# A change to a kernel

A Trainium2 kernel in raw Bass for eight cores. Each change is traced through the code before it is run; then its result is given, and at the end why.

## The inputs

From the reference program:

~~~python
kernel_name = 'mk_recurrent_d1_jaxref_1024_8783a4'
~~~

The reference program's inputs, by name, type and shape, before any split over the cores:

~~~text
L0_attn_x: float32 [8, 4096, 1024]
L0_attn_decay_logit: float32 [1024]
L0_attn_W: float32 [1024, 1024]
L0_attn_b: float32 [1024]
L0_attn_conv_w: float32 [1024, 1, 5]
L0_attn_conv_b: float32 [1024]
L0_ffn_cn_w1: float32 [1024, 1024]
L0_ffn_cn_b1: float32 [1024]
L0_ffn_cn_w2: float32 [1024, 512]
L0_ffn_cn_b2: float32 [512]
L0_ffn_cn_w3: float32 [512, 256]
L0_ffn_cn_b3: float32 [256]
L0_ffn_cn_w4: float32 [256, 1]
L0_ffn_cn_b4: float32 [1]
L0_ffn_gc_w1: float32 [1024, 512]
L0_ffn_gc_b1: float32 [512]
L0_ffn_gc_w2: float32 [512, 256]
L0_ffn_gc_b2: float32 [256]
L0_ffn_gc_w3: float32 [256, 1]
L0_ffn_gc_b3: float32 [1]
L0_ffn_adaptive_range: float32 [1]
~~~

## The kernel

This version passes the check below. Parts that the changes do not touch are left out, as marked.

~~~python
import numpy as np
from contextlib import ExitStack
import concourse.bass as bass
import concourse.mybir as mybir
from concourse.bass_utils import run_bass_kernel_spmd
F32 = mybir.dt.float32
BF16 = mybir.dt.bfloat16
AF = mybir.ActivationFunctionType
ALU = mybir.AluOpType
AX = mybir.AxisListType
P = 128
D = 1024
NCH = D // P
T = 4096
TT = 256
NT = T // TT
NB = T // P
EPS = 1e-5
N_CORES = 8
GROUPS = [(0,), (1,), (2, 3), (4, 5), (6, 7), (8, 9), (10, 11), (12, 13), (14,), (15,)]
def group_of(i):
    return [i in g for g in GROUPS].index(True)
SV_DL = 0
SV_BATT = 8
SV_CONVB = 16
# ... lines 26 to 30 left out
SV_CW = 44
SV_W4 = 84
SV_G3 = 86
SV = 88
def build_nc():
    nc = bass.Bass("TRN2", target_bir_lowering=False)
    xt = nc.dram_tensor("x_t", [NT, P, NCH * TT], F32, kind="ExternalInput").ap()
    xr_h = nc.dram_tensor("x_n", [NT, P, 2 * D], F32, kind="ExternalInput").ap()
    wts_h = nc.dram_tensor("w_ret_t", [4, P, 2 * D], F32, kind="ExternalInput").ap()
    w1_h = nc.dram_tensor("cn_w1", [P, NCH, D], F32, kind="ExternalInput").ap()
    w2_h = nc.dram_tensor("cn_w2", [P, NCH, 512], F32, kind="ExternalInput").ap()
    w3_h = nc.dram_tensor("cn_w3", [P, 4, 256], F32, kind="ExternalInput").ap()
    g1_h = nc.dram_tensor("gc_w1", [P, NCH, 512], F32, kind="ExternalInput").ap()
    g2_h = nc.dram_tensor("gc_w2", [P, 4, 256], F32, kind="ExternalInput").ap()
    sv_h = nc.dram_tensor("svec", [P, SV], F32, kind="ExternalInput").ap()
    sr_h = nc.dram_tensor("srow", [1, 4], F32, kind="ExternalInput").ap()
    yt = nc.dram_tensor("y_t", [NT, P, NCH * TT], F32, kind="ExternalOutput").ap()
    scr = nc.dram_tensor("scr_stats", [NB * 2 * P], F32, kind="Internal").ap()
    uses = [0] * 8
    slot = {}
    held = [None] * 8
    def place(key, bank):
        slot[key] = (bank, uses[bank], held[bank])
        uses[bank] += 1
        held[bank] = key
    held[6] = ("z", 0)
    held[7] = ("z", 1)
    place(("mr", 0), 4)
    place(("mr", 1), 5)
    for j in range(4):
        place(("u", 0, j), (2 * j) % 6)
        place(("v", 0, j), (2 * j + 1) % 6)
    place(("l2", 0, 0, 0), 2)
    place(("l2", 0, 0, 1), 3)
    place(("l3", 0, 0), 4)
    place(("l4", 0, 0), 5)
    for d in range(4):
        place(("a", 0, d), d)
    place("gz", 4)
    place("g1", 5)
    place("g2", 6)
    place("g3", 7)
    for k in range(NT):
        if k > 0:
            place(("a", k, 0), 0)
            place(("a", k, 1), 1)
            place(("a", k, 2), 5)
            place(("a", k, 3), 6)
        place(("l2", k, 1, 0), 2)
        place(("l2", k, 1, 1), 3)
        place(("l3", k, 1), 4)
        place(("l4", k, 1), 7)
        if k + 1 < NT:
            for j in range(4):
                place(("u", k + 1, j), 2 * j)
                place(("v", k + 1, j), 2 * j + 1)
        place(("l2", k, 2, 0), 0)
        place(("l2", k, 2, 1), 1)
        if k + 1 < NT:
            place(("l2", k + 1, 0, 0), 2)
            place(("l2", k + 1, 0, 1), 3)
        place(("l3", k, 2), 4)
        if k + 1 < NT:
            place(("l3", k + 1, 0), 5)
        place(("l4", k, 2), 6)
        if k + 1 < NT:
            place(("l4", k + 1, 0), 7)
    with ExitStack() as ctx:
        e_ = ctx.enter_context
        def sb(name, shape, dt):
            return e_(nc.sbuf_tensor(name, shape, dt))
        def sem(name):
            return e_(nc.semaphore(name))
        wtsb = sb("wtsb", [P, NCH, D], BF16)
# ... lines 105 to 123 left out
        ones_f = sb("ones_f", [P, P], F32)
# ... lines 125 to 129 left out
        stat = sb("stat", [P, NB, 2], F32)
# ... lines 131 to 133 left out
        MR = sb("MR", [P, 512], F32)
# ... lines 135 to 139 left out
        Vs = sb("Vs", [P, NCH, TT], F32)
        h1 = [sb(f"h1_{i}", [P, NCH, TT], BF16) for i in range(2)]
        h2 = [sb(f"h2_{i}", [P, 4, TT], BF16) for i in range(2)]
        h3 = [sb(f"h3_{i}", [P, 2, TT], BF16) for i in range(2)]
# ... lines 144 to 149 left out
        be3 = sb("be3", [P, TT], F32)
        sv_ = [sb(f"sret{i}", [P, NCH * TT], F32) for i in range(2)]
        Zb = sb("Zb", [P, NCH * TT], F32)
        Gb = sb("Gb", [P, NCH * TT], F32)
        xr = [sb(f"xr{i}", [P, NCH * TT], F32) for i in range(2)]
        pb = [e_(nc.psum_tensor(f"pb{i}", [P, 512], F32)) for i in range(8)]
        gw1b = pre[:].rearrange("p a b t -> p (a b t)").bitcast(BF16).rearrange("p (c m) -> p c m", c=NCH)
        ring = [xr[0], xr[1], Zb, Gb, xn[2]]
        z_row = scanb[0:1].rearrange("p c t -> p (c t)")
        spread = scanb[:].rearrange("p c t -> p (c t)")
        ident = Us[:, 0, 0:P]
        def ct(t):
            return t[:].rearrange("p (c t) -> p c t", c=NCH)
        def bl(t):
            return t[:].rearrange("p (b f) -> p b f", b=2)
        s_small = sem("s_small")
        s_w1 = sem("s_w1")
        s_w2 = sem("s_w2")
        s_w3 = sem("s_w3")
        s_g1 = sem("s_g1")
        s_g2 = sem("s_g2")
        s_wst = [sem(f"s_wst{i}") for i in range(2)]
        s_rl = [sem(f"s_rl{i}") for i in range(5)]
        s_x = [sem(f"s_x{i}") for i in range(3)]
        s_mr = sem("s_mr")
        s_scr = sem("s_scr")
        s_xr = [sem(f"s_xr{i}") for i in range(2)]
        s_out = [sem(f"s_out{i}") for i in range(2)]
        s_full = [sem(f"s_full{i}") for i in range(8)]
        s_at = sem("s_at")
        s_set = sem("s_set")
        s_diag = sem("s_diag")
        s_wc = sem("s_wc")
        s_w1n = sem("s_w1n")
        s_id = sem("s_id")
        s_ag = sem("s_ag")
        s_ve = sem("s_ve")
        s_sq = sem("s_sq")
        s_r = sem("s_r")
        s_mrT = sem("s_mrT")
        s_spread = sem("s_spread")
        s_z = sem("s_z")
        s_bn = sem("s_bn")
        s_gd = sem("s_gd")
        s_ga = sem("s_ga")
        s_ln1 = sem("s_ln1")
        s_xn = sem("s_xn")
        s_cast = sem("s_cast")
        s_halo = sem("s_halo")
# ... lines 199 to 217 left out
        def emptied(key):
# ... lines 219 to 223 left out
            if kind == "z":
                return s_gd, 1
            if kind == "mr":
                return s_xn, k + 1
            if kind == "u":
                return s_ku, 4 * k + key[2] + 1
            if kind == "v":
                return s_uv, 4 * k + key[2] + 1
            if kind == "l2":
                return s_h2[key[2]], 4 * k + 2 * key[3] + 2
            if kind == "l3":
                return s_h3[key[2]], 2 * k + 2
            if kind == "l4":
                return s_tk[key[2]], k + 1
            return s_ev, 4 * k + key[2] + 1
        @block.sync
        def _(sync):
            sync.dma_start(out=svec[:], in_=sv_h).then_inc(s_small, 16)
            sync.dma_start(out=srb[:], in_=sr_h.broadcast_to([P, 4])).then_inc(s_small, 16)
            def ring_load(i):
                if i >= 5:
                    sync.wait_ge(s_z, i - 4)
                sync.dma_start(out=ring[i % 5][:], in_=xr_h[i]).then_inc(s_rl[i % 5], 16)
            def x_load(k):
                sync.dma_start(out=xn[k % 3][:], in_=xt[k]).then_inc(s_x[k % 3], 16)
            def w_load(i):
                if i >= 2:
                    sync.wait_ge(s_wc, i - 1)
                sync.dma_start(out=sv_[i % 2][:], in_=wts_h[i]).then_inc(s_wst[i % 2], 16)
            def mr_load(k):
                if k >= 3:
                    sync.wait_ge(s_xn, k)
                sync.wait_ge(s_scr, 128)
                sync.dma_start(out=MR[:], in_=scr[k * 512:(k + 1) * 512].partition_broadcast(P)).then_inc(s_mr, 16)
            ring_load(0)
            x_load(0)
            ring_load(1)
            ring_load(2)
            x_load(1)
            ring_load(3)
            ring_load(4)
            w_load(0)
            w_load(1)
            for i in range(5, 10):
                ring_load(i)
            w_load(2)
            ring_load(10)
            ring_load(11)
            w_load(3)
            for i in range(12, NT):
                ring_load(i)
            for h in range(2):
                sync.wait_ge(s_mrT, h + 1)
                dst = scr[h * 4096:(h + 1) * 4096].rearrange("(j i q) -> i j q", i=4, q=32)
                for i in range(4):
                    sync.dma_start(out=dst[i], in_=mrT[h][32 * i:32 * i + 32, :]).then_inc(s_scr, 16)
            for k in range(NT + 1):
                if k + 2 < NT:
                    if k == 0:
                        sync.wait_ge(s_z, 15)
                    else:
                        sync.wait_ge(s_out3, k)
                    x_load(k + 2)
                    mr_load(k + 2)
                if k < NT:
                    if k < 2:
                        sync.wait_ge(s_z, NT)
                    else:
                        sync.wait_ge(s_out[k % 2], 16 * (k // 2))
                    sync.dma_start(out=xr[k % 2][:], in_=xt[k]).then_inc(s_xr[k % 2], 16)
                if k >= 1:
                    sync.wait_ge(s_fin, k)
                    sync.dma_start(out=yt[k - 1], in_=xr[(k - 1) % 2][:]).then_inc(s_out[(k - 1) % 2], 16)
            sync.wait_ge(s_out[0], 16 * (NT // 2))
            sync.wait_ge(s_out[1], 16 * (NT // 2))
        @block.gpsimd
        def _(pool):
# ... lines 301 to 306 left out
            for i in range(40):
                d = pool.affine_select(
# ... lines 309 to 311 left out
                    base=0, channel_multiplier=-1)
            d.then_inc(s_diag, 1)
            def halo(k):
                if k + 1 < NT:
                    pool.wait_ge(s_xn, k + 2)
                    pool.tensor_copy(out=xnb[k % 2][:, :, TT + 2:TT + 4], in_=ct(xn[(k + 1) % 3])[:, :, 0:2])
                    if k >= 1:
                        pool.wait_ge(s_ev, 4 * k)
                    pool.tensor_copy(out=xnb[(k + 1) % 2][:, :, 0:2],
                                     in_=ct(xn[k % 3])[:, :, TT - 2:TT]).then_inc(s_halo, 1)
                else:
                    pool.wait_ge(s_ev, 4 * (k - 1))
                    pool.memset(xnb[k % 2][:, :, TT + 2:TT + 4], 0.0).then_inc(s_halo, 1)
            pool.memset(xnb[0][:, :, 0:2], 0.0)
            pool.wait_ge(s_r, 2)
            pool.dma_start(out=w2b[:], in_=w2_h).then_inc(s_w2, 16)
            pool.dma_start(out=w3b[:], in_=w3_h).then_inc(s_w3, 16)
            halo(0)
            pool.wait_ge(s_r, 4)
            pool.dma_start(out=gw1b, in_=g1_h).then_inc(s_g1, 16)
            pool.dma_start(out=gw2b[:], in_=g2_h).then_inc(s_g2, 16)
# ... lines 333 to 335 left out
        def _(act):
            act.wait_ge(s_small, 32)
            act.activation(out=a_t[:], in_=svec[:, SV_DL:SV_DL + 8], func=AF.Tanh, scale=0.5).then_inc(s_at, 1)
            def filled(key):
                b, before, _ = slot[key]
                act.wait_ge(s_full[b], before + 1)
                return pb[b]
            def root(g):
                a, b = 2 * GROUPS[g][0], 2 * GROUPS[g][-1] + 2
                act.wait_ge(s_ve, g + 1)
                act.activation(out=sd[:, a:b], in_=sd[:, a:b], func=AF.Sqrt).then_inc(s_sq, 1)
            def cast_x(k):
                act.wait_ge(s_xn, k + 1)
                act.activation(out=xnb[k % 2][:, :, 2:TT + 2], in_=ct(xn[k % 3]), func=AF.Copy).then_inc(s_cast, 1)
            def cast_scan(k):
                act.wait_ge(s_scan, k + 1)
                act.activation(out=svb[:], in_=scanb[:], func=AF.Copy).then_inc(s_sv, 1)
            def gelu_u(k, j):
                bank = filled(("u", k, j))
                for m in (0, 1):
                    act.activation(out=h1[1][:, 2 * j + m, :], in_=bank[:, m * TT:(m + 1) * TT], func=AF.Gelu,
                                   bias=svec[:, SV_B1 + 2 * j + m:SV_B1 + 2 * j + m + 1]).then_inc(s_h1[0], 1)
            def keep_uv(k, j):
                bank = filled(("u", k, j))
                if k >= 1:
                    act.wait_ge(s_pre, 8 * (k - 1) + 4 + j + 1)
                act.activation(out=Us[:, 2 * j:2 * j + 2, :], in_=bank[:].rearrange("p (c t) -> p c t", c=2),
                               func=AF.Copy).then_inc(s_ku, 1)
                bank = filled(("v", k, j))
                act.activation(out=Vs[:, 2 * j:2 * j + 2, :], in_=bank[:].rearrange("p (c t) -> p c t", c=2),
                               func=AF.Copy).then_inc(s_uv, 1)
            def gelu_pre(k, c, j):
                n = 8 * k + 4 * (c - 1) + j
                act.wait_ge(s_pre, n + 1)
                for m in (0, 1):
                    act.activation(out=h1[0][:, 2 * j + m, :], in_=pre[:, n % 4, m, :], func=AF.Gelu,
                                   bias=svec[:, SV_B1 + 2 * j + m:SV_B1 + 2 * j + m + 1]).then_inc(s_h1[c], 1)
            def gelu2(k, c, d):
                bank = filled(("l2", k, c, d))
                for m in (0, 1):
                    e = 2 * d + m
                    act.activation(out=h2[c == 0][:, e, :], in_=bank[:, m * TT:(m + 1) * TT], func=AF.Gelu,
                                   bias=svec[:, SV_B2 + e:SV_B2 + e + 1]).then_inc(s_h2[c], 1)
            def gelu3(k, c):
                bank = filled(("l3", k, c))
                for m in (0, 1):
                    act.activation(out=h3[c == 0][:, m, :], in_=bank[:, m * TT:(m + 1) * TT], func=AF.Gelu,
                                   bias=svec[:, SV_B3 + m:SV_B3 + m + 1]).then_inc(s_h3[c], 1)
            def tanh_k(k, c):
                bank = filled(("l4", k, c))
                act.activation(out=tk[c][:], in_=bank[:, 0:TT], func=AF.Tanh, scale=0.5,
                               bias=half_b[:, 0:1]).then_inc(s_tk[c], 1)
            def evict(k, d):
                bank = filled(("a", k, d))
                if d == 0 and k >= 2:
                    act.wait_ge(s_fin, k - 1)
                for m in (0, 1):
                    e = 2 * d + m
                    a = act.activation(out=ct(sv_[k % 2])[:, e, :], in_=bank[:, m * TT:(m + 1) * TT],
                                       func=AF.Identity, bias=bsum[:, e:e + 1])
                a.then_inc(s_ev, 1)
            def tanh_out(k):
                act.wait_ge(s_out3, k + 1)
                if k >= 1:
                    act.wait_ge(s_fin, k)
                act.activation(out=Gb[:], in_=Zb[:], func=AF.Silu).then_inc(s_tg, 1)
            act.wait_ge(s_set, 1)
            root(0)
            root(1)
            cast_x(0)
            root(2)
            for j in range(4):
                gelu_u(0, j)
                keep_uv(0, j)
                if j == 1:
                    root(3)
            root(4)
            cast_x(1)
            cast_scan(0)
            gelu2(0, 0, 0)
            gelu2(0, 0, 1)
            gelu3(0, 0)
            tanh_k(0, 0)
            for g in range(5, 10):
                root(g)
            evict(0, 0)
            evict(0, 1)
            bank = filled("g1")
            for m in range(4):
                a = act.activation(out=gch1b[:, m:m + 1], in_=bank[:, m:m + 1], func=AF.Gelu,
                                   bias=svec[:, SV_GB1 + m:SV_GB1 + m + 1])
            a.then_inc(s_ga, 1)
            evict(0, 2)
            bank = filled("g2")
            for m in range(2):
                a = act.activation(out=gch2b[:, m:m + 1], in_=bank[:, m:m + 1], func=AF.Gelu,
                                   bias=svec[:, SV_GB2 + m:SV_GB2 + m + 1])
            a.then_inc(s_ga, 1)
            evict(0, 3)
            bank = filled("g3")
            act.activation(out=tgf[:, 0:1], in_=bank[:, 0:1], func=AF.Tanh, scale=0.5,
                           bias=half_b[:, 1:2]).then_inc(s_ga, 1)
            for k in range(NT):
                gelu_pre(k, 1, 0)
                if k >= 1:
                    evict(k, 0)
                gelu_pre(k, 1, 1)
                if k >= 1:
                    evict(k, 1)
                gelu_pre(k, 1, 2)
                gelu_pre(k, 1, 3)
                if k >= 1:
                    evict(k, 2)
                    if k + 1 < NT:
                        cast_x(k + 1)
                gelu2(k, 1, 0)
                gelu2(k, 1, 1)
                gelu3(k, 1)
                if k >= 1:
                    evict(k, 3)
                tanh_k(k, 1)
                if k >= 1:
                    tanh_out(k - 1)
                for j in range(4):
                    if k + 1 < NT:
                        gelu_u(k + 1, j)
# ... lines 462 to 479 left out
        def _(dve):
# ... lines 481 to 487 left out
            for cc in range(2):
                dve.tensor_copy(out=w4b[:, cc, :], in_=svec[:, SV_W4 + cc:SV_W4 + cc + 1].broadcast_to([P, P]))
                dve.tensor_copy(out=gw3b[:, cc, :], in_=svec[:, SV_G3 + cc:SV_G3 + cc + 1].broadcast_to([P, P]))
            dve.memset(ones_f[:], 1.0)
            dve.memset(carry[:], 0.0).then_inc(s_set, 1)
            dve.wait_ge(s_set, 1)
            def stats(g):
                for i in GROUPS[g]:
                    dve.wait_ge(s_rl[i % 5], 16 * (i // 5 + 1))
                    for b in range(2):
                        for h in range(2):
                            n = dve.bn_stats(out=bnst[:, 2 * (i % 2) + b, h, :],
                                             in_=bl(ring[i % 5])[:, b, h * 512:(h + 1) * 512])
                n.then_inc(s_bn, 1)
                dve.wait_ge(s_bn, g + 1)
                for i in GROUPS[g]:
                    for b in range(2):
                        n = dve.bn_aggr(out=stat[:, 2 * i + b, :], in_=bnst[:, 2 * (i % 2) + b, :, :])
                n.then_inc(s_ag, 1)
                dve.wait_ge(s_ag, g + 1)
                a, b = 2 * GROUPS[g][0], 2 * GROUPS[g][-1] + 2
                dve.tensor_scalar(out=sd[:, a:b], in0=stat[:, a:b, 1], scalar1=float(EPS),
                                  scalar2=None, op0=ALU.add).then_inc(s_ve, 1)
            def inverse(g):
                a, b = 2 * GROUPS[g][0], 2 * GROUPS[g][-1] + 2
                dve.wait_ge(s_sq, g + 1)
                dve.reciprocal(out=stat[:, a:b, 1], in_=sd[:, a:b]).then_inc(s_r, 1)
            def turn(h):
                dve.wait_ge(s_r, group_of(8 * h + 7) + 1)
                dve.transpose(out=mrT[h][:],
                              in_=stat[:, 16 * h:16 * h + 16, :].rearrange("p b s -> p (b s)")).then_inc(s_mrT, 1)
            def spread_out(k):
                dve.wait_ge(s_id, 2)
                dve.wait_ge(s_r, group_of(k) + 1)
                for b in range(2):
                    for s in range(2):
                        n = 4 * k + 2 * b + s
                        i = dve.tensor_scalar(out=spread[:, n * P:(n + 1) * P], in0=ident,
                                              scalar1=stat[:, 2 * k + b, s:s + 1], scalar2=None, op0=ALU.mult)
                i.then_inc(s_spread, 1)
            def normalise(k):
                x4 = xn[k % 3][:].rearrange("p (c b q) -> p c b q", c=NCH, b=2)
                if k < 2:
                    dve.wait_ge(s_full[4 + k], slot[("mr", k)][1] + 1)
                    mr4 = pb[4 + k][:].rearrange("p (b s q) -> p b s q", b=2, s=2)
                else:
                    dve.wait_ge(s_mr, 16 * (k - 1))
                    mr4 = MR[:].rearrange("p (b s q) -> p b s q", b=2, s=2)
                dve.wait_ge(s_x[k % 3], 16 * (k // 3 + 1))
                dve.tensor_sub(out=x4, in0=x4,
                               in1=mr4[:, :, 0, :].unsqueeze(1).broadcast_to([P, NCH, 2, P])).then_inc(s_ln1, 1)
                dve.wait_ge(s_ln1, k + 1)
                dve.tensor_mul(out=x4, in0=x4,
                               in1=mr4[:, :, 1, :].unsqueeze(1).broadcast_to([P, NCH, 2, P])).then_inc(s_xn, 1)
            def scan(k):
                dve.wait_ge(s_xn, max(k + 1, 2))
                if k >= 1:
                    dve.wait_ge(s_sv, k)
                    dve.wait_ge(s_car, k)
                for c in range(NCH):
                    s = dve.tensor_tensor_scan(
                        out=scanb[:, c, :], data0=a_s[:, c:c + 1].broadcast_to([P, TT]),
                        data1=ct(xn[k % 3])[:, c, :], initial=carry[:, c:c + 1], op0=ALU.mult, op1=ALU.add)
                s.then_inc(s_scan, 1)
                dve.wait_ge(s_scan, k + 1)
                dve.tensor_copy(out=carry[:], in_=scanb[:, :, TT - 1]).then_inc(s_car, 1)
            def scale_w(i):
                dve.wait_ge(s_wst[i % 2], 16 * (i // 2 + 1))
                for b in range(2):
                    c = 2 * i + b
                    w = dve.tensor_scalar(out=wtsb[:, c, :], in0=bl(sv_[i % 2])[:, b, :],
                                          scalar1=oma[:, c:c + 1], scalar2=None, op0=ALU.mult)
                w.then_inc(s_wc, 1)
            n_kd = [0]
            def settle(inst):
                inst.then_inc(s_kd, 1)
                n_kd[0] += 1
                dve.wait_ge(s_kd, n_kd[0])
            def pair(t):
                return t[:].unsqueeze(1).broadcast_to([P, 2, TT])
            def whole(t):
                return t[:].unsqueeze(1).broadcast_to([P, NCH, TT])
            def coupling(c):
                return dve.tensor_scalar(out=tk[c][:], in0=tk[c][:], scalar1=c1col[:], scalar2=c0col[:],
                                         op0=ALU.mult, op1=ALU.add)
            def cycle1(k):
                dve.wait_ge(s_tk[0], k + 1)
                settle(coupling(0))
                def mul(j):
                    n = 8 * k + j
                    dve.wait_ge(s_uv, 4 * k + j + 1)
                    if k >= 1:
                        dve.wait_ge(s_h1[2], 8 * (k - 1) + 2 * j + 2)
                    dve.tensor_mul(out=pre[:, n % 4, :, :], in0=pair(tk[0]),
                                   in1=Vs[:, 2 * j:2 * j + 2, :]).then_inc(s_pm, 1)
                def add(j):
                    n = 8 * k + j
                    dve.wait_ge(s_pm, n + 1)
                    dve.tensor_add(out=pre[:, n % 4, :, :], in0=pre[:, n % 4, :, :],
                                   in1=Us[:, 2 * j:2 * j + 2, :]).then_inc(s_pre, 1)
# ... lines 588 to 592 left out
            def cycle2(k):
# ... lines 594 to 599 left out
                def mul(j):
                    n = 8 * k + 4 + j
                    dve.wait_ge(s_h1[1], 8 * k + 2 * j + 2)
                    dve.tensor_mul(out=pre[:, n % 4, :, :], in0=pair(al2), in1=Us[:, 2 * j:2 * j + 2, :])
                    dve.tensor_mul(out=Vs[:, 2 * j:2 * j + 2, :], in0=pair(be2),
                                   in1=Vs[:, 2 * j:2 * j + 2, :]).then_inc(s_pm, 1)
                def add(j):
                    n = 8 * k + 4 + j
                    dve.wait_ge(s_pm, n + 1)
                    dve.tensor_add(out=pre[:, n % 4, :, :], in0=pre[:, n % 4, :, :],
                                   in1=Vs[:, 2 * j:2 * j + 2, :]).then_inc(s_pre, 1)
# ... lines 611 to 615 left out
            def rotate(k):
# ... lines 617 to 622 left out
                settle(dve.tensor_add(out=be3[:], in0=be2[:], in1=kt[1][:]))
                dve.tensor_mul(out=ct(Zb), in0=whole(al3), in1=ct(x))
                dve.wait_ge(s_halo, k + 1)
                dve.wait_ge(s_cast, k + 1)
                dve.tensor_mul(out=ct(x), in0=whole(be3), in1=ct(x)).then_inc(s_zm, 1)
                dve.wait_ge(s_zm, k + 1)
                dve.tensor_add(out=ct(Zb)[:, 0:2, :], in0=ct(Zb)[:, 0:2, :], in1=ct(x)[:, 4:6, :])
                dve.tensor_sub(out=ct(Zb)[:, 2:4, :], in0=ct(Zb)[:, 2:4, :], in1=ct(x)[:, 6:8, :])
                dve.tensor_sub(out=ct(Zb)[:, 4:6, :], in0=ct(Zb)[:, 4:6, :], in1=ct(x)[:, 0:2, :])
                dve.tensor_add(out=ct(Zb)[:, 6:8, :], in0=ct(Zb)[:, 6:8, :],
                               in1=ct(x)[:, 2:4, :]).then_inc(s_out3, 1)
            def finish(k):
                dve.wait_ge(s_tg, k + 1)
                dve.wait_ge(s_ev, 4 * k + 4)
                dve.tensor_mul(out=Gb[:], in0=Gb[:], in1=sv_[k % 2][:]).then_inc(s_f2, 1)
                dve.wait_ge(s_f2, k + 1)
                dve.wait_ge(s_xr[k % 2], 16 * (k // 2 + 1))
                dve.tensor_add(out=xr[k % 2][:], in0=Gb[:], in1=xr[k % 2][:]).then_inc(s_fin, 1)
            stats(0)
            inverse(0)
            spread_out(0)
            stats(1)
            inverse(1)
            spread_out(1)
            normalise(0)
            dve.wait_ge(s_w1, 16)
            dve.tensor_scalar(out=w1n[:], in0=w1b[:, 2:6, :], scalar1=-1.0, scalar2=None,
                              op0=ALU.mult).then_inc(s_w1n, 1)
            stats(2)
            inverse(2)
            normalise(1)
            scan(0)
            stats(3)
            inverse(3)
            scale_w(0)
            scale_w(1)
            stats(4)
            inverse(4)
            turn(0)
            stats(5)
            inverse(5)
            scale_w(2)
            stats(6)
            inverse(6)
            scale_w(3)
            for g in range(7, 10):
                stats(g)
                inverse(g)
            turn(1)
            dve.wait_ge(s_r, len(GROUPS))
            settle(dve.tensor_mul(out=rm[:], in0=stat[:, :, 0], in1=stat[:, :, 1]))
            dve.reduce_sum(out=rmsum[:], in_=rm[:], axis=AX.X)
            dve.wait_ge(s_sv, 1)
            dve.wait_ge(s_car, 1)
            dve.wait_ge(s_z, NT)
            for h in range(2):
                i = dve.tensor_copy(out=z_row[:, h * 512:(h + 1) * 512], in_=pb[6 + h][0:1, :])
            i.then_inc(s_gd, 1)
            dve.wait_ge(s_full[4], slot["gz"][1] + 1)
            dve.tensor_scalar(out=gcvb[:], in0=pb[4][:, 0:8], scalar1=pb[4][:, 8:9], scalar2=float(1.0 / T),
                              op0=ALU.subtract, op1=ALU.mult).then_inc(s_gd, 1)
            dve.wait_ge(s_ga, 3)
            settle(dve.tensor_mul(out=tgf[:, 1:2], in0=tgf[:, 0:1], in1=srb[:, 2:3]))
            dve.tensor_scalar(out=c0col[:], in0=tgf[:, 1:2], scalar1=0.7, scalar2=0.1, op0=ALU.mult, op1=ALU.add)
            settle(dve.tensor_scalar(out=c1col[:], in0=srb[:, 2:3], scalar1=0.3, scalar2=None, op0=ALU.mult))
            for k in range(NT):
                cycle1(k)
                if k >= 1:
                    rotate(k - 1)
                cycle2(k)
                if k + 1 < NT:
                    scan(k + 1)
                if k + 2 < NT:
                    normalise(k + 2)
                if k >= 1:
                    finish(k - 1)
# ... lines 699 to 701 left out
        def _(pe):
            def empty(key):
                b, _, before = slot[key]
                if before is not None:
                    pe.wait_ge(*emptied(before))
                return pb[b], s_full[b]
            def z_sum(i):
                pe.wait_ge(s_r, group_of(i) + 1)
                for b in range(2):
                    for h in range(2):
                        n = 2 * i + b
                        m = pe.matmul(out=pb[6 + h][0:1, :], lhsT=stat[:, n, 1:2],
                                      rhs=bl(ring[i % 5])[:, b, h * 512:(h + 1) * 512],
                                      start=(n == 0), stop=(n == NB - 1))
                m.then_inc(s_z, 1)
            def spread_rows(k):
                bank, full = empty(("mr", k))
                pe.wait_ge(s_spread, k + 1)
                for n in range(4):
                    i = pe.matmul(out=bank[:, n * P:(n + 1) * P], lhsT=ones_f[:],
                                  rhs=spread[:, (4 * k + n) * P:(4 * k + n + 1) * P], start=True, stop=True)
                i.then_inc(full, 1)
            def u_net(k, j):
                bank, full = empty(("u", k, j))
                x = xnb[k % 2]
                for m in (0, 1):
                    e = slice((2 * j + m) * P, (2 * j + m + 1) * P)
                    for cc in range(NCH):
                        i = pe.matmul(out=bank[:, m * TT:(m + 1) * TT], lhsT=w1b[:, cc, e],
                                      rhs=x[:, cc, 2:TT + 2], start=(cc == 0), stop=(cc == NCH - 1))
                i.then_inc(full, 1)
            def v_net(k, j):
                bank, full = empty(("v", k, j))
                x = xnb[k % 2]
                for m in (0, 1):
                    e = slice((2 * j + m) * P, (2 * j + m + 1) * P)
                    parts = [(w1b[:, 0, e], 4), (w1b[:, 1, e], 5), (w1n[:, 0, e], 6), (w1n[:, 1, e], 7),
                             (w1n[:, 2, e], 0), (w1n[:, 3, e], 1), (w1b[:, 6, e], 2), (w1b[:, 7, e], 3)]
                    for n, (w, cc) in enumerate(parts):
                        i = pe.matmul(out=bank[:, m * TT:(m + 1) * TT], lhsT=w, rhs=x[:, cc, 2:TT + 2],
                                      start=(n == 0), stop=(n == NCH - 1))
                i.then_inc(full, 1)
            def layer2(k, c):
                for d in range(2):
                    bank, full = empty(("l2", k, c, d))
                    for m in (0, 1):
                        e = 2 * d + m
                        for cc in range(NCH):
                            if e == 0 and cc % 2 == 0:
                                pe.wait_ge(s_h1[c], 8 * k + cc + 2)
                            i = pe.matmul(out=bank[:, m * TT:(m + 1) * TT], lhsT=w2b[:, cc, e * P:(e + 1) * P],
                                          rhs=h1[c == 0][:, cc, :], start=(cc == 0), stop=(cc == NCH - 1))
                    i.then_inc(full, 1)
            def layer3(k, c):
                bank, full = empty(("l3", k, c))
                for m in (0, 1):
                    for cc in range(4):
                        if m == 0 and cc % 2 == 0:
                            pe.wait_ge(s_h2[c], 4 * k + cc + 2)
                        i = pe.matmul(out=bank[:, m * TT:(m + 1) * TT], lhsT=w3b[:, cc, m * P:(m + 1) * P],
                                      rhs=h2[c == 0][:, cc, :], start=(cc == 0), stop=(cc == 3))
                i.then_inc(full, 1)
            def layer4(k, c):
                bank, full = empty(("l4", k, c))
                for cc in range(2):
                    pe.wait_ge(s_h3[c], 2 * k + cc + 1)
                    i = pe.matmul(out=bank[:, 0:TT], lhsT=w4b[:, cc, :], rhs=h3[c == 0][:, cc, :],
                                  start=(cc == 0), stop=(cc == 1))
                i.then_inc(full, 1)
            def attention(k, e):
                key = ("a", k, e // 2)
                bank, full = empty(key) if e % 2 == 0 else (pb[slot[key][0]], s_full[slot[key][0]])
                if e == 0:
                    pe.wait_ge(s_sv, k + 1)
                    pe.wait_ge(s_halo, k + 1)
                o = bank[:, (e % 2) * TT:(e % 2 + 1) * TT]
                for c in range(NCH):
                    pe.matmul(out=o, lhsT=wtsb[:, c, e * P:(e + 1) * P], rhs=svb[:, c, :],
                              start=(c == 0), stop=False)
                for t in range(5):
                    i = pe.matmul(out=o, lhsT=diag[:, e * 5 + t, :], rhs=xnb[k % 2][:, e, t:t + TT],
                                  start=False, stop=(t == 4))
                if e % 2 == 1:
                    i.then_inc(full, 1)
            pe.wait_ge(s_set, 1)
            spread_rows(0)
            z_sum(0)
            spread_rows(1)
            z_sum(1)
            z_sum(2)
            pe.wait_ge(s_w1, 16)
            pe.wait_ge(s_w1n, 1)
            pe.wait_ge(s_cast, 1)
            u_net(0, 0)
            v_net(0, 0)
            u_net(0, 1)
            v_net(0, 1)
            z_sum(3)
            u_net(0, 2)
            v_net(0, 2)
            u_net(0, 3)
            v_net(0, 3)
            for i in range(4, 7):
                z_sum(i)
            pe.wait_ge(s_w2, 16)
            layer2(0, 0)
            pe.wait_ge(s_w3, 16)
            layer3(0, 0)
            layer4(0, 0)
            for i in range(7, 14):
                z_sum(i)
            pe.wait_ge(s_wc, 4)
            pe.wait_ge(s_diag, 1)
            for e in range(4):
                attention(0, e)
            for i in range(14, NT):
                z_sum(i)
            bank, full = empty("gz")
            pe.wait_ge(s_gd, 1)
            for c in range(NCH):
                pe.matmul(out=bank[:, c:c + 1], lhsT=z_row[:, c * P:(c + 1) * P], rhs=ones_f[0:1, 0:1],
                          start=True, stop=True)
            pe.matmul(out=bank[:, 8:9], lhsT=ones_f[:], rhs=rmsum[:], start=True, stop=True).then_inc(full, 1)
            attention(0, 4)
            attention(0, 5)
            bank, full = empty("g1")
            pe.wait_ge(s_gd, 2)
            pe.wait_ge(s_g1, 16)
            for m in range(4):
                for c in range(NCH):
                    i = pe.matmul(out=bank[:, m:m + 1], lhsT=gw1b[:, c, m * P:(m + 1) * P],
                                  rhs=gcvb[:, c:c + 1], start=(c == 0), stop=(c == NCH - 1))
            i.then_inc(full, 1)
            attention(0, 6)
            bank, full = empty("g2")
            pe.wait_ge(s_ga, 1)
            pe.wait_ge(s_g2, 16)
            for m in range(2):
                for c in range(4):
                    i = pe.matmul(out=bank[:, m:m + 1], lhsT=gw2b[:, c, m * P:(m + 1) * P],
                                  rhs=gch1b[:, c:c + 1], start=(c == 0), stop=(c == 3))
            i.then_inc(full, 1)
            attention(0, 7)
            bank, full = empty("g3")
            pe.wait_ge(s_ga, 2)
            for c in range(2):
                i = pe.matmul(out=bank[:, 0:1], lhsT=gw3b[:, c, :], rhs=gch2b[:, c:c + 1],
                              start=(c == 0), stop=(c == 1))
            i.then_inc(full, 1)
            for k in range(NT):
                if k >= 1:
                    for e in range(6):
                        attention(k, e)
                layer2(k, 1)
                if k >= 1:
                    attention(k, 6)
                layer3(k, 1)
                if k >= 1:
                    attention(k, 7)
                layer4(k, 1)
                if k + 1 < NT:
                    pe.wait_ge(s_cast, k + 2)
                    for j in range(4):
                        u_net(k + 1, j)
                        v_net(k + 1, j)
# ... lines 867 to 876 left out
def kernel(**inputs):
    x = np.asarray(inputs["L0_attn_x"], dtype=np.float32)
    W = np.asarray(inputs["L0_attn_W"], dtype=np.float32)
    svec = np.zeros((P, SV), dtype=np.float32)
    def col_layout(v, nch):
        return np.ascontiguousarray(np.asarray(v, dtype=np.float32).reshape(nch, P).T)
# ... lines 883 to 898 left out
    def w_layout(w, nch):
        w = np.asarray(w, np.float32)
        return np.ascontiguousarray(w.reshape(nch, P, w.shape[1]).transpose(1, 0, 2))
# ... lines 902 to 929 left out
~~~

## The check

Each version is built for the chip and then run in the instruction-level simulator with its race detector on. The run must end, and the outputs must be finite and agree with the reference within bounds. A version can fail by a data race, a semaphore race, a deadlock, NaN or inf, wrong values, a read of memory that it has not written, or a refusal by the build. The simulator fills memory that was never written with NaN and refuses most reads of bytes that still belong to an earlier tile.

## Change 1, to the kernel above

~~~diff
--- before.py
+++ after.py
@@ -58,24 +58,21 @@
     place(("mr", 0), 4)
     place(("mr", 1), 5)
     for j in range(4):
-        place(("u", 0, j), (2 * j) % 6)
-        place(("v", 0, j), (2 * j + 1) % 6)
-    place(("l2", 0, 0, 0), 2)
-    place(("l2", 0, 0, 1), 3)
-    place(("l3", 0, 0), 4)
-    place(("l4", 0, 0), 5)
-    for d in range(4):
-        place(("a", 0, d), d)
+        place(("u", 0, j), (2 * j) % 4)
+        place(("v", 0, j), (2 * j + 1) % 4)
+    place(("l2", 0, 0, 0), 0)
+    place(("l2", 0, 0, 1), 1)
+    place(("l3", 0, 0), 2)
+    place(("l4", 0, 0), 3)
     place("gz", 4)
-    place("g1", 5)
-    place("g2", 6)
-    place("g3", 7)
+    place("g1", 2)
+    place("g2", 3)
+    place("g3", 4)
     for k in range(NT):
-        if k > 0:
-            place(("a", k, 0), 0)
-            place(("a", k, 1), 1)
-            place(("a", k, 2), 5)
-            place(("a", k, 3), 6)
+        place(("a", k, 0), 0)
+        place(("a", k, 1), 1)
+        place(("a", k, 2), 5)
+        place(("a", k, 3), 6)
         place(("l2", k, 1, 0), 2)
         place(("l2", k, 1, 1), 3)
         place(("l3", k, 1), 4)
@@ -155,6 +152,8 @@
         pb = [e_(nc.psum_tensor(f"pb{i}", [P, 512], F32)) for i in range(8)]
         gw1b = pre[:].rearrange("p a b t -> p (a b t)").bitcast(BF16).rearrange("p (c m) -> p c m", c=NCH)
         ring = [xr[0], xr[1], Zb, Gb, xn[2]]
+        wst = [sv_[0], sv_[1], xr[1], Zb]
+        zacc = h1[0][:].rearrange("p c t -> p (c t)").bitcast(F32)
         z_row = scanb[0:1].rearrange("p c t -> p (c t)")
         spread = scanb[:].rearrange("p c t -> p (c t)")
         ident = Us[:, 0, 0:P]
@@ -168,7 +167,7 @@
         s_w3 = sem("s_w3")
         s_g1 = sem("s_g1")
         s_g2 = sem("s_g2")
-        s_wst = [sem(f"s_wst{i}") for i in range(2)]
+        s_wst = [sem(f"s_wst{i}") for i in range(4)]
         s_rl = [sem(f"s_rl{i}") for i in range(5)]
         s_x = [sem(f"s_x{i}") for i in range(3)]
         s_mr = sem("s_mr")
@@ -189,6 +188,7 @@
         s_mrT = sem("s_mrT")
         s_spread = sem("s_spread")
         s_z = sem("s_z")
+        s_za = sem("s_za")
         s_bn = sem("s_bn")
         s_gd = sem("s_gd")
         s_ga = sem("s_ga")
@@ -243,13 +243,18 @@
             def ring_load(i):
                 if i >= 5:
                     sync.wait_ge(s_z, i - 4)
+                    if i >= 6:
+                        sync.wait_ge(s_za, (i - 4) // 2)
                 sync.dma_start(out=ring[i % 5][:], in_=xr_h[i]).then_inc(s_rl[i % 5], 16)
             def x_load(k):
                 sync.dma_start(out=xn[k % 3][:], in_=xt[k]).then_inc(s_x[k % 3], 16)
             def w_load(i):
-                if i >= 2:
-                    sync.wait_ge(s_wc, i - 1)
-                sync.dma_start(out=sv_[i % 2][:], in_=wts_h[i]).then_inc(s_wst[i % 2], 16)
+                if i == 2:
+                    sync.wait_ge(s_z, 12)
+                    sync.wait_ge(s_za, 6)
+                if i == 3:
+                    sync.wait_ge(s_z, 13)
+                sync.dma_start(out=wst[i][:], in_=wts_h[i]).then_inc(s_wst[i], 16)
             def mr_load(k):
                 if k >= 3:
                     sync.wait_ge(s_xn, k)
@@ -257,21 +262,13 @@
                 sync.dma_start(out=MR[:], in_=scr[k * 512:(k + 1) * 512].partition_broadcast(P)).then_inc(s_mr, 16)
             ring_load(0)
             x_load(0)
-            ring_load(1)
-            ring_load(2)
+            for i in range(1, 10):
+                ring_load(i)
             x_load(1)
-            ring_load(3)
-            ring_load(4)
-            w_load(0)
-            w_load(1)
-            for i in range(5, 10):
+            for i in range(10, NT):
                 ring_load(i)
-            w_load(2)
-            ring_load(10)
-            ring_load(11)
-            w_load(3)
-            for i in range(12, NT):
-                ring_load(i)
+            for i in range(4):
+                w_load(i)
             for h in range(2):
                 sync.wait_ge(s_mrT, h + 1)
                 dst = scr[h * 4096:(h + 1) * 4096].rearrange("(j i q) -> i j q", i=4, q=32)
@@ -281,6 +278,7 @@
                 if k + 2 < NT:
                     if k == 0:
                         sync.wait_ge(s_z, 15)
+                        sync.wait_ge(s_za, 7)
                     else:
                         sync.wait_ge(s_out3, k)
                     x_load(k + 2)
@@ -288,6 +286,8 @@
                 if k < NT:
                     if k < 2:
                         sync.wait_ge(s_z, NT)
+                        sync.wait_ge(s_za, NT // 2)
+                        sync.wait_ge(s_wc, 4)
                     else:
                         sync.wait_ge(s_out[k % 2], 16 * (k // 2))
                     sync.dma_start(out=xr[k % 2][:], in_=xt[k]).then_inc(s_xr[k % 2], 16)
@@ -410,49 +410,41 @@
                 if j == 1:
                     root(3)
             root(4)
-            cast_x(1)
             cast_scan(0)
+            root(5)
             gelu2(0, 0, 0)
             gelu2(0, 0, 1)
             gelu3(0, 0)
             tanh_k(0, 0)
-            for g in range(5, 10):
+            for g in range(6, 10):
                 root(g)
-            evict(0, 0)
-            evict(0, 1)
             bank = filled("g1")
             for m in range(4):
                 a = act.activation(out=gch1b[:, m:m + 1], in_=bank[:, m:m + 1], func=AF.Gelu,
                                    bias=svec[:, SV_GB1 + m:SV_GB1 + m + 1])
             a.then_inc(s_ga, 1)
-            evict(0, 2)
             bank = filled("g2")
             for m in range(2):
                 a = act.activation(out=gch2b[:, m:m + 1], in_=bank[:, m:m + 1], func=AF.Gelu,
                                    bias=svec[:, SV_GB2 + m:SV_GB2 + m + 1])
             a.then_inc(s_ga, 1)
-            evict(0, 3)
             bank = filled("g3")
             act.activation(out=tgf[:, 0:1], in_=bank[:, 0:1], func=AF.Tanh, scale=0.5,
                            bias=half_b[:, 1:2]).then_inc(s_ga, 1)
             for k in range(NT):
                 gelu_pre(k, 1, 0)
-                if k >= 1:
-                    evict(k, 0)
+                evict(k, 0)
                 gelu_pre(k, 1, 1)
-                if k >= 1:
-                    evict(k, 1)
+                evict(k, 1)
                 gelu_pre(k, 1, 2)
                 gelu_pre(k, 1, 3)
-                if k >= 1:
-                    evict(k, 2)
-                    if k + 1 < NT:
-                        cast_x(k + 1)
+                evict(k, 2)
+                if k + 1 < NT:
+                    cast_x(k + 1)
                 gelu2(k, 1, 0)
                 gelu2(k, 1, 1)
                 gelu3(k, 1)
-                if k >= 1:
-                    evict(k, 3)
+                evict(k, 3)
                 tanh_k(k, 1)
                 if k >= 1:
                     tanh_out(k - 1)
@@ -512,6 +504,16 @@
                 a, b = 2 * GROUPS[g][0], 2 * GROUPS[g][-1] + 2
                 dve.wait_ge(s_sq, g + 1)
                 dve.reciprocal(out=stat[:, a:b, 1], in_=sd[:, a:b]).then_inc(s_r, 1)
+            def z_part(i):
+                x = bl(ring[i % 5])[:, 1, :]
+                dve.wait_ge(s_r, group_of(i) + 1)
+                if i == 1:
+                    dve.tensor_scalar(out=zacc, in0=x, scalar1=stat[:, 2 * i + 1, 1:2], scalar2=None,
+                                      op0=ALU.mult).then_inc(s_za, 1)
+                else:
+                    dve.wait_ge(s_za, i // 2)
+                    dve.scalar_tensor_tensor(out=zacc, in0=x, scalar=stat[:, 2 * i + 1, 1:2], in1=zacc,
+                                             op0=ALU.mult, op1=ALU.add).then_inc(s_za, 1)
             def turn(h):
                 dve.wait_ge(s_r, group_of(8 * h + 7) + 1)
                 dve.transpose(out=mrT[h][:],
@@ -540,7 +542,9 @@
                 dve.tensor_mul(out=x4, in0=x4,
                                in1=mr4[:, :, 1, :].unsqueeze(1).broadcast_to([P, NCH, 2, P])).then_inc(s_xn, 1)
             def scan(k):
-                dve.wait_ge(s_xn, max(k + 1, 2))
+                dve.wait_ge(s_xn, k + 1)
+                if k == 0:
+                    dve.wait_ge(s_full[5], slot[("mr", 1)][1] + 1)
                 if k >= 1:
                     dve.wait_ge(s_sv, k)
                     dve.wait_ge(s_car, k)
@@ -552,10 +556,10 @@
                 dve.wait_ge(s_scan, k + 1)
                 dve.tensor_copy(out=carry[:], in_=scanb[:, :, TT - 1]).then_inc(s_car, 1)
             def scale_w(i):
-                dve.wait_ge(s_wst[i % 2], 16 * (i // 2 + 1))
+                dve.wait_ge(s_wst[i], 16)
                 for b in range(2):
                     c = 2 * i + b
-                    w = dve.tensor_scalar(out=wtsb[:, c, :], in0=bl(sv_[i % 2])[:, b, :],
+                    w = dve.tensor_scalar(out=wtsb[:, c, :], in0=bl(wst[i])[:, b, :],
                                           scalar1=oma[:, c:c + 1], scalar2=None, op0=ALU.mult)
                 w.then_inc(s_wc, 1)
             n_kd = [0]
@@ -644,43 +648,43 @@
             stats(1)
             inverse(1)
             spread_out(1)
+            z_part(1)
             normalise(0)
             dve.wait_ge(s_w1, 16)
             dve.tensor_scalar(out=w1n[:], in0=w1b[:, 2:6, :], scalar1=-1.0, scalar2=None,
                               op0=ALU.mult).then_inc(s_w1n, 1)
-            stats(2)
-            inverse(2)
-            normalise(1)
-            scan(0)
-            stats(3)
-            inverse(3)
-            scale_w(0)
-            scale_w(1)
-            stats(4)
-            inverse(4)
-            turn(0)
-            stats(5)
-            inverse(5)
-            scale_w(2)
-            stats(6)
-            inverse(6)
-            scale_w(3)
-            for g in range(7, 10):
+            for g in range(2, 5):
                 stats(g)
                 inverse(g)
+                z_part(GROUPS[g][1])
+                if g == 3:
+                    scan(0)
+            turn(0)
+            for g in range(5, 8):
+                stats(g)
+                inverse(g)
+                z_part(GROUPS[g][1])
+            normalise(1)
+            stats(8)
+            inverse(8)
+            stats(9)
+            inverse(9)
+            z_part(15)
             turn(1)
             dve.wait_ge(s_r, len(GROUPS))
             settle(dve.tensor_mul(out=rm[:], in0=stat[:, :, 0], in1=stat[:, :, 1]))
             dve.reduce_sum(out=rmsum[:], in_=rm[:], axis=AX.X)
             dve.wait_ge(s_sv, 1)
             dve.wait_ge(s_car, 1)
-            dve.wait_ge(s_z, NT)
+            dve.wait_ge(s_z, NT + 1)
             for h in range(2):
                 i = dve.tensor_copy(out=z_row[:, h * 512:(h + 1) * 512], in_=pb[6 + h][0:1, :])
             i.then_inc(s_gd, 1)
             dve.wait_ge(s_full[4], slot["gz"][1] + 1)
             dve.tensor_scalar(out=gcvb[:], in0=pb[4][:, 0:8], scalar1=pb[4][:, 8:9], scalar2=float(1.0 / T),
                               op0=ALU.subtract, op1=ALU.mult).then_inc(s_gd, 1)
+            for i in range(4):
+                scale_w(i)
             dve.wait_ge(s_ga, 3)
             settle(dve.tensor_mul(out=tgf[:, 1:2], in0=tgf[:, 0:1], in1=srb[:, 2:3]))
             dve.tensor_scalar(out=c0col[:], in0=tgf[:, 1:2], scalar1=0.7, scalar2=0.1, op0=ALU.mult, op1=ALU.add)
@@ -707,12 +711,12 @@
                 return pb[b], s_full[b]
             def z_sum(i):
                 pe.wait_ge(s_r, group_of(i) + 1)
-                for b in range(2):
+                for b in range(2 - i % 2):
                     for h in range(2):
                         n = 2 * i + b
                         m = pe.matmul(out=pb[6 + h][0:1, :], lhsT=stat[:, n, 1:2],
                                       rhs=bl(ring[i % 5])[:, b, h * 512:(h + 1) * 512],
-                                      start=(n == 0), stop=(n == NB - 1))
+                                      start=(n == 0), stop=False)
                 m.then_inc(s_z, 1)
             def spread_rows(k):
                 bank, full = empty(("mr", k))
@@ -789,6 +793,7 @@
             spread_rows(1)
             z_sum(1)
             z_sum(2)
+            z_sum(3)
             pe.wait_ge(s_w1, 16)
             pe.wait_ge(s_w1n, 1)
             pe.wait_ge(s_cast, 1)
@@ -796,34 +801,32 @@
             v_net(0, 0)
             u_net(0, 1)
             v_net(0, 1)
-            z_sum(3)
+            z_sum(4)
+            z_sum(5)
             u_net(0, 2)
             v_net(0, 2)
             u_net(0, 3)
             v_net(0, 3)
-            for i in range(4, 7):
+            for i in range(6, 10):
                 z_sum(i)
             pe.wait_ge(s_w2, 16)
             layer2(0, 0)
             pe.wait_ge(s_w3, 16)
             layer3(0, 0)
             layer4(0, 0)
-            for i in range(7, 14):
+            for i in range(10, NT):
                 z_sum(i)
-            pe.wait_ge(s_wc, 4)
-            pe.wait_ge(s_diag, 1)
-            for e in range(4):
-                attention(0, e)
-            for i in range(14, NT):
-                z_sum(i)
+            pe.wait_ge(s_za, NT // 2)
+            for h in range(2):
+                m = pe.matmul(out=pb[6 + h][0:1, :], lhsT=ones_f[:, 0:1], rhs=zacc[:, h * 512:(h + 1) * 512],
+                              start=False, stop=True)
+            m.then_inc(s_z, 1)
             bank, full = empty("gz")
             pe.wait_ge(s_gd, 1)
             for c in range(NCH):
                 pe.matmul(out=bank[:, c:c + 1], lhsT=z_row[:, c * P:(c + 1) * P], rhs=ones_f[0:1, 0:1],
                           start=True, stop=True)
             pe.matmul(out=bank[:, 8:9], lhsT=ones_f[:], rhs=rmsum[:], start=True, stop=True).then_inc(full, 1)
-            attention(0, 4)
-            attention(0, 5)
             bank, full = empty("g1")
             pe.wait_ge(s_gd, 2)
             pe.wait_ge(s_g1, 16)
@@ -832,7 +835,6 @@
                     i = pe.matmul(out=bank[:, m:m + 1], lhsT=gw1b[:, c, m * P:(m + 1) * P],
                                   rhs=gcvb[:, c:c + 1], start=(c == 0), stop=(c == NCH - 1))
             i.then_inc(full, 1)
-            attention(0, 6)
             bank, full = empty("g2")
             pe.wait_ge(s_ga, 1)
             pe.wait_ge(s_g2, 16)
@@ -841,23 +843,21 @@
                     i = pe.matmul(out=bank[:, m:m + 1], lhsT=gw2b[:, c, m * P:(m + 1) * P],
                                   rhs=gch1b[:, c:c + 1], start=(c == 0), stop=(c == 3))
             i.then_inc(full, 1)
-            attention(0, 7)
             bank, full = empty("g3")
             pe.wait_ge(s_ga, 2)
             for c in range(2):
                 i = pe.matmul(out=bank[:, 0:1], lhsT=gw3b[:, c, :], rhs=gch2b[:, c:c + 1],
                               start=(c == 0), stop=(c == 1))
             i.then_inc(full, 1)
+            pe.wait_ge(s_wc, 4)
+            pe.wait_ge(s_diag, 1)
             for k in range(NT):
-                if k >= 1:
-                    for e in range(6):
-                        attention(k, e)
+                for e in range(6):
+                    attention(k, e)
                 layer2(k, 1)
-                if k >= 1:
-                    attention(k, 6)
+                attention(k, 6)
                 layer3(k, 1)
-                if k >= 1:
-                    attention(k, 7)
+                attention(k, 7)
                 layer4(k, 1)
                 if k + 1 < NT:
                     pe.wait_ge(s_cast, k + 2)
~~~

### Trace

1. Hunks in order.
- Bank plan: tile 0's u/v cycle over banks 0–3; l2, l3, l4 of cycle 0 take 0, 1, 2, 3; gz, g1, g2, g3 take 4, 2, 3, 4; `("a", 0, d)` joins the general pattern 0, 1, 5, 6.
- New views `wst` over `sv_`, `xr[1]`, `Zb`, and `zacc` over `h1[0]`; four `s_wst`; new `s_za`.
- Sync: ring loads also wait `s_za`; weights load last; x_load(1) follows ring 9; xr loads also wait `s_za` and `s_wc`.
- ACT: evict(0, d) and cast_x(1) move into the loop; root(5) precedes gelu2(0,0,*).
- DVE: `z_part`; scan waits `s_full[5]`; normalise(1) and scale_w move later.
- PE: odd z_sum does only b=0; a final matmul adds zacc; attention(0) moves into the loop.

2. Does the z split cover each row block once? Even i: `range(2 - i % 2)` gives b=0,1. Odd i: b=0 only. `z_part` takes b=1 for i=1, then `GROUPS[g][1]` for g=2..7 gives 3, 5, 7, 9, 11, 13, then 15. That is all eight odd values. The final matmul with `ones_f[:, 0:1]` sums zacc over partitions. `start` is true only for n=0 in each bank; the rest accumulate, as the Trainium skill's PSUM page requires of a group. Nothing else writes banks 6 or 7 until it ends. The sum is right.

3. Is zacc legal and owned? h1[0] is 8*256 bf16 = 2048 elements, 1024 F32, and x is `[P, 1024]`; the halves of 512 fit one bank. i=1 writes it with tensor_scalar, so nothing unwritten is read. Each later part waits `s_za, i // 2`: i=3 waits 1, i=9 waits 4, i=15 waits 7, matching the previous increments. PE waits 8. All operands are SBUF F32 from partition 0, within VectorE's two tensor streams. The next writer is gelu_pre(0,1,0), behind `s_pre`, which follows DVE's `s_z, NT + 1`. The 17th increment is on the last zacc matmul, so overwrite is ordered. layer2(0,0) reads h1[1], a different buffer.

4. Can a ring slot be overwritten early? Load 6 replaces 1: `s_z` 2 and `s_za` (6-4)//2=1. Load 8 replaces 3: `s_za` 2. Load 10 replaces 5: 3. Load 14 replaces 9: 5. Load 15 replaces 10, even, needing `s_z` 11 only. Load 5 replaces 0, also even. Stats reads precede `s_r`, on which z_sum waits. x_load(2) into xn[2] follows ring 14: `s_z` 15 covers it, and `s_za` 7 includes part 9. No slot is early.

5. Weights. wst[2]=xr[1], last ring user 11: `s_z` 12, `s_za` 6 is exactly part 11. wst[3]=Zb, last user 12: `s_z` 13, with part 7 covered by 6. Each has its own semaphore, awaited at 16. xr reloads wait `s_wc` 4, so xr[1] is not lost before scale_w(2). rotate(0) writes Zb on DVE after scale_w(3). evict(0) writes sv_[0] only after a bank fill whose attention stands behind PE's `s_wc, 4`.

6. Banks and fill counts. Bank 0: u(0,0), u(0,2), l2(0,0,0), a(0,0); PE issues in that order. Bank 2: u(0,1), u(0,3), l3(0,0), g1, so ACT waits g1 at 4. Bank 3 is parallel, ending in g2. Bank 4: mr0, gz, g3, l3(0,1). Bank 5: mr1, a(0,2), behind `s_xn` 2. Banks 6 and 7 go from z to a(0,3) and l4(0,1), behind `s_gd` 1. Reuse waits: u(0,2) needs `s_ku` 1, and ACT has then also finished gelu_u on that bank; l2(0,0,0) needs `s_ku` 3; g1 needs `s_h3[0]` 2; g2 needs `s_tk[0]` 1; a(0,0) needs `s_h2[0]` 2.
The branch of `emptied` for gz/g1/g2/g3 is partly left out. Independently of it, PE waits `s_gd` 2 before g1, hence before g3 reuses bank 4, and that increment is on the gcvb read. g1's reader is awaited by `s_ga` 1 before g2 and g2's by `s_ga` 2 before g3, so l2(0,1,*) is ordered too. For l3(0,1) in bank 4, its h2 inputs stem from cycle1, after DVE's `s_ga, 3`. No PSUM conflict remains.

7. Does scan(0), now before normalise(1), damage spread? spread aliases scanb. Scan waits `s_full[5]` at 1, incremented by spread_rows(1)'s last matmul; rows(0) preceded it on PE. xn[0] is ready by `s_xn` 1. z_row overwrites scanb only after `s_sv` 1 and `s_car` 1, and scan(1) comes after gz's fill was awaited. Closed.

8. Deadlock over prologue groups. Root(3) needs u/v(0,0..1), which need z_sum(3), i.e. `s_r` 3: available from inverse(2), whose root(2) follows cast_x(0). z_sum(4),(5) need `s_r` 4, then u/v(0,2..3) run; root(4) and cast_scan(0) need stats(4) and scan(0), both ahead on DVE. Stats(5) needs ring 9, needing `s_z` 5: z_sum(4) done. Root(5) runs before gelu2, so `s_r` 6 lets z_sum(8),(9) finish and layer2(0,0) start. If root(5) came after gelu2, PE and ACT would block each other; the move prevents that.
Stats(6) needs ring 11, `s_z` 7: z_sum(6), needing `s_r` 5. Root(6) follows tanh_k(0,0), fed by layer4(0,0), whose weights were issued before Pool's halo wait. Stats(7) needs ring 13: `s_z` 9, `s_za` 4. Stats(9) needs ring 15: `s_z` 11, z_sum(10) with `s_r` 7. All reachable.

9. Does the later normalise(1) stall Pool? halo(0) waits `s_xn` 2, then issues the g1/g2 loads. normalise(1) needs mr1's fill and x_load(1), issued after ring 9; neither depends on gc weights. PE takes g1 later. Sync proceeds through turn(0) and turn(1) to the scr writes, and its wait on `s_wc` 4 depends on gz only.

10. First loop trip. PE: attention e=0..5 needs `s_sv` 1, `s_halo` 1, `s_xn` 2, `s_wc` 4. ACT interleaves gelu_pre and evict(0,0..2), then cast_x(1), whose `s_cast` 2 PE awaits only after layer4(0,1). attention 6 follows layer2, 7 follows layer3; evict(0,3) precedes tanh_k(0,1). PE never needs that evict before layer4. halo(1)'s `s_ev` 4 comes then. u(1,0) waits `s_ev` 1, u(1,3) waits 4: both met. cycle1/cycle2 are partly left out, but the printed waits involve no attention result. Middle (k=7) and last (k=15) trips keep their order; k=15 skips cast_x and u/v.

11. Do svb and xnb survive until the delayed attention(0)? cast_x(1) writes xnb[1], attention(0) reads xnb[0]. halo(1) waits `s_ev` 4 before xnb[0]'s left edge. cast_scan(1)'s call is in left-out lines of the ACT block; they follow the printed evict(0,3), which awaits attention(0,7), so svb is safe.

12. Weighing: no fault found. The riskiest access is zacc over h1[0], closed by `dve.wait_ge(s_z, NT + 1)`; next is root ordering, closed by root(5)'s place. Residual doubt lies in left-out lines and the builder's acceptance of the bitcast view. The forecast is a pass.

Verdict before the run: it passes the check (chance of passing: 88 in 100).

### Result

The version passed the check.

## Why change 1 passed

A near version deadlocked:

~~~text
DeadlockException: Deadlock detected!
simulate(): machine quiescent with 5 timeline(s) still parked — deadlock:
  Core 0: DVE waits for ACT, ACT waits for PE, PE waits for DVE.
  Core 0: DVE is stuck at I-2288 (EventSemaphore, just before kernel.py:505): s_sq (Sem140) is 5 and must be >= 6. ACT I-418 (Activation, kernel.py:346) would add 1, but comes 12 instructions after I-406, where ACT is stuck; 4 more instructions would add to it.
[cut]
~~~

From that version to this one:

~~~diff
--- before.py
+++ after.py
@@ -412,9 +412,10 @@
             root(4)
             cast_scan(0)
+            root(5)
             gelu2(0, 0, 0)
             gelu2(0, 0, 1)
             gelu3(0, 0)
             tanh_k(0, 0)
-            for g in range(5, 10):
+            for g in range(6, 10):
                 root(g)
             bank = filled("g1")
~~~

The place where this version could most easily have locked is the order of ACT's roots. ACT's `gelu2(0, 0, 0)` waits for a fill that PE makes in `layer2(0, 0)`. Before that, PE runs `for i in range(6, 10): z_sum(i)`. Blocks 8 and 9 are group 5, so `z_sum(8)` waits for `s_r` at 6, and the sixth increment comes from `inverse(5)` on DVE. That call waits for `s_sq` at 6, which is `root(5)` on ACT.

In this version `root(5)` stands before `gelu2(0, 0, 0)`, so the sixth increment needs nothing from `layer2(0, 0)`. Root 6 may stay later: the z_sums before `layer2(0, 0)` need `s_r` at 6 at most, and block 10 comes after `layer4(0, 0)`.

The near version kept root 5 in `range(5, 10)`, behind all of cycle 0's gelus. Its message reports `s_sq` at 5 where 6 is needed, with the adding Activation I-418 twelve instructions after I-406, where ACT is stuck, and four more adders behind it: roots 6 to 9. DVE waits for ACT, ACT for PE, PE for DVE. That I-406 belongs to `gelu2(0, 0, 0)` is likely, since the message does not name it. The rule comes from code and message: each engine here stops at its first unmet wait, so an increment that stands behind that wait in its stream is not made until the wait is met.

On a chip. No chip run of this version is shown, and a pass in the simulator leaves that open.

The trace in hindsight. The forecast was right. Step 8 decided it: it walked `s_r` 6 back to root(5) and said that root(5) after gelu2 would block, which the near version's run confirms.

Step 8's "PE and ACT would block each other" leaves out DVE: the cycle has three engines. Its "layer4(0,0), whose weights were issued before Pool's halo wait" is false as well: `layer4` reads `w4b`, which DVE copies from `svec`, and the loads that Pool issues right before `halo(0)` are `w2b` and `w3b`, for `layer2` and `layer3`. Step 9's "depends on gz only" is false: `scale_w(i)` also waits for `s_wst[i]` at 16. Step 4's "needing `s_z` 11 only" is false of the code: load 15 also waits for `s_za` at (15-4)//2 = 5.

Step 6 set the partly left-out `emptied` aside; step 10 leaned on partly left-out cycles and step 11 on a left-out call. The pass settles, for the simulator, the order doubts and the builder's acceptance of the bitcast view.

To carry over. When in-order engine streams are regrouped, take each wait that now stands earlier in one engine's stream, here the z_sums before `layer2(0, 0)`, and follow its producer through the other engines to check that none sits behind a wait on the work being delayed.
